# A change to a kernel

A Trainium2 kernel in raw Bass. Each change is traced through the code before it is run; then its result is given, and at the end why.

## The kernel

This version passes the check below. Parts that the changes do not touch are left out, as marked.

~~~python
from contextlib import ExitStack
import concourse.bass as bass
from concourse import mybir
F32 = mybir.dt.float32
I32 = mybir.dt.int32
U32 = mybir.dt.uint32
ALU = mybir.AluOpType
ACT = mybir.ActivationFunctionType
AX = mybir.AxisListType
P = 128
EPS = 1e-5
LAMBDA = 0.01
NEG = -3.0e38
def decoder_layer(nc, x, ctx_in, W_q, W_k, W_v, W_o, W_down, W_upk, W_upv, xWv, xbv, xWo, xbo,
                  ln_g, ln_b, router, eg, eb, W1, b1, W2, b2, Wo, bo, out):
    B, S, D = x.shape
    assert S == P and D == P
    H = 16
    HD = D // H
    DL = W_down.shape[1]
    HALF = H // 2
    E, _, HID = W1.shape
    CH = HID // P
    GH = 32 // HD
    GRP = H // GH
    SCALE = float(D) ** -0.5
    TILE = 2 * P
    N = B * S
    TILES = 2 * N // TILE + E - 1
    MAXT = N // TILE
# ... lines 31 to 36 stand in the diff
    KIMG_H = HD * GH * S + S
    KIMG = H * KIMG_H
    kimg = nc.dram_tensor("key_image", [2, KIMG], F32)
    with ExitStack() as es:
        def sb(name, shape, dt=F32):
            return es.enter_context(nc.sbuf_tensor(name, shape, dt))
        def sem(name):
            return es.enter_context(nc.semaphore(name))
# ... lines 45 to 51 left out
        ones = sb("ones", [P, P])
# ... lines 53 to 99 left out
        iota_e = sb("iota_e", [P, E])
        oh = sb("oh", [P, 2, 2, E])
        both = sb("both", [P, E])
        cum = sb("cum", [P, E])
        rnk = sb("rnk", [P, 2, 2, E])
# ... lines 105 to 112 stand in the diff
        ps_m = es.enter_context(nc.psum_tensor("ps_m", [P, 3, 4, P], F32))
        mix_v, mix_s = ps_a[:, 0:S], ps_a[:, S:2 * S]
# ... lines 115 to 117 left out
        m2e, late_o = ps_m[:, 2, 2, 2 * E:3 * E], ps_m[:, 2, 3, :]
        ld_w = sem("ld_w"); ld_k = sem("ld_k"); ld_x = sem("ld_x"); ld_c = sem("ld_c"); ld_p = sem("ld_p"); ld_e = sem("ld_e")
        cst = sem("cst"); rcst = sem("rcst"); su_v = sem("su_v"); su_p = sem("su_p"); su_a = sem("su_a")
        filled = sem("filled"); scattered = sem("scattered")
        x_trans = sem("x_trans"); xT_ready = sem("xT_ready")
        q_done = sem("q_done"); k_done = sem("k_done"); q_ready = sem("q_ready"); k_ready = sem("k_ready")
        k_clear = sem("k_clear"); zeroed = sem("zeroed"); k_stored = sem("k_stored")
        k_spread = [sem("k_spread0"), sem("k_spread1")]
        v_done = sem("v_done"); v_ready = sem("v_ready")
        scored = sem("scored"); decayed = sem("decayed"); maxed0 = sem("maxed0"); maxed1 = sem("maxed1")
        shifted = sem("shifted"); exped0 = sem("exped0"); exped1 = sem("exped1")
        p_trans = [sem(f"p_trans{i}") for i in range(4)]; pT_ready = [sem(f"pT_ready{i}") for i in range(4)]
        mixed = sem("mixed"); decayq = [sem(f"decayed{i}") for i in range(4)]
        sums_inv = sem("sums_inv"); attT_ready = sem("attT_ready"); projected = sem("projected")
        stat1 = sem("stat1"); mean1 = sem("mean1"); eps1 = sem("eps1"); rstd1 = sem("rstd1"); x1_ready = sem("x1_ready"); x1b_ready = sem("x1b_ready")
        c_trans = sem("c_trans"); cT_ready = sem("cT_ready"); vp_done = sem("vp_done"); vpT_ready = sem("vpT_ready")
        gram = sem("gram"); gm_ready = sem("gm_ready"); gmax_ready = sem("gmax_ready"); gexp = sem("gexp")
        ginv = sem("ginv"); gA_ready = sem("gA_ready")
        o_done = sem("o_done"); oT_ready = sem("oT_ready"); x_out = sem("x_out")
        stat2 = sem("stat2"); mean2 = sem("mean2"); eps2 = sem("eps2"); nm_ready = sem("nm_ready"); nm1_ready = sem("nm1_ready"); gained = sem("gained"); scaled = sem("scaled"); rstd2 = sem("rstd2"); x2_ready = sem("x2_ready")
        xc_ready = sem("xc_ready"); xf_ready = sem("xf_ready")
        stat4 = sem("stat4"); mean4 = sem("mean4"); eps4 = sem("eps4"); rstd4 = sem("rstd4"); xhat_ready = sem("xhat_ready")
        f_trans = sem("f_trans"); fT_ready = sem("fT_ready"); routed = sem("routed")
# ... lines 141 to 147 stand in the diff
        def ever(b):
            return 0 <= b < B
        def upto(eng, s, b):
# ... lines 151 to 160 stand in the diff
        w1t = sb("w1t", [P, 2, HID]); w2t = sb("w2t", [P, 2, HID]); wot = sb("wot", [P, 2, CH, D])
        xst = sb("xst", [P, 2, 2, RW])
        mine = sb("mine", [P, 2]); dest = sb("dest", [P, TILES, 2], U32)
        prt = sb("prt", [P, 3, PRM]); bot = sb("bot", [P, 3, D])
        xg = sb("xg", [P, 2, TILE])
        x2c = sb("x2c", [P, CH, TILE]); sil = sb("sil", [P, CH, TILE]); hid = sb("hid", [P, 2, CH, TILE])
        yt = sb("yt", [P, 2, 2, D])
        w_in = [sem("w_in0"), sem("w_in1")]; wo_in = [sem("wo_in0"), sem("wo_in1")]; s_in = [sem("s_in0"), sem("s_in1")]
        p_in = sem("p_in"); b_in = sem("b_in"); s_trans = sem("s_trans"); xg_ready = sem("xg_ready")
        up = sem("up"); biased = sem("biased"); clipped = sem("clipped"); silued = sem("silued")
        gated = sem("gated"); hid_ready = sem("hid_ready"); down = sem("down"); y_sum = sem("y_sum")
        y_ready = sem("y_ready"); y_out = sem("y_out")
        own = sem("own"); aimed = sem("aimed")
# ... lines 174 to 176 left out
        got = [sem(f"got{i}") for i in range(len(LOADS))]; stored = sem("stored")
        gates_ready = sem("gates_ready"); spread = sem("spread"); summed = sem("summed")
        stat5 = sem("stat5"); mean5 = sem("mean5"); rstd5 = sem("rstd5")
        nm5_ready = sem("nm5_ready"); fin_ready = sem("fin_ready")
# ... lines 181 to 186 left out
        ps_x2 = [t[:, 0:2, :].rearrange("p a b -> p (a b)") for t in banks]
        ps_x1 = [t[:, 2:4, :].rearrange("p a b -> p (a b)") for t in banks]
        def ps_y(n):
            return ps_m[:, 1 if n < MIXED else n % 2, 0:2, :].rearrange("p a b -> p (a b)")
        def ps_x(n):
            return ps_t[:, 0, 0:TILE] if n == 0 else ps_a[:, 0:TILE]
# ... lines 193 to 198 stand in the diff
            @block.sync
            def _(sp):
# ... lines 201 to 208 left out
                sp.dma_start(bo_row[:, :], xbo.rearrange("(a n) -> a n", a=1).to_broadcast([P, D])).then_inc(ld_p, 16)
                sp.dma_start(gain_row[:, :], ln_g.rearrange("(a n) -> a n", a=1).to_broadcast([P, D])).then_inc(ld_p, 16)
                sp.dma_start(offset_row[:, :], ln_b.rearrange("(a n) -> a n", a=1).to_broadcast([P, D])).then_inc(ld_p, 16)
                sp.dma_start(router_w[:, :], router).then_inc(ld_p, 16)
                def spread_keys(b):
# ... lines 214 to 216 left out
                    sp.dma_start(bass.AP(img.tensor, img.offset, [[KIMG_H, H], [GH * S, HD], [1, S]]),
# ... lines 218 to 220 left out
                    sp.dma_start(kbd[:, b % 3, :, :].rearrange("p j s -> p (j s)"),
                                 bass.AP(img.tensor, img.offset, [[GH * KIMG_H, P // 32], [GH * S, 32], [1, GH * S]])
                                 ).then_inc(k_spread[b % 2], 16)
                sp.wait_ge(k_clear, 32)
                for b in range(B):
# ... lines 226 to 228 left out
                    if b % 4 == 2 and b + 2 < B:
                        n = b + 2
# ... lines 231 to 237 stand in the diff
                    if i + 2 == FULL:
# ... lines 239 to 245 stand in the diff
                        down_one = expert(i)
                    if has(i, -2):
# ... lines 248 to 255 stand in the diff
                        before(sp, up, CH * (n - 1))
                        sp.dma_start(w2t[:, q, :], W2[up_one].rearrange("a d h -> (a d) h")).then_inc(w_in[q], 16)
                        sp.dma_start(w1t[:, q, :], W1[up_one].rearrange("a d h -> (a d) h")).then_inc(w_in[q], 16)
                    if has(i, 0):
                        before(sp, down, CH * (i - 1))
# ... lines 261 to 267 stand in the diff
                                 ).then_inc(got[i], 16)
                for t in range(0, B, 2):
# ... lines 270 to 273 left out
            def _(pool):
                pool.memset(ident[:, :], 0.0).then_inc(cst, 1)
                pool.wait_ge(cst, 1)
                pool.affine_select(out=ident[:, :], in_=ident[:, :], compare_op=ALU.not_equal, fill=1.0,
                                   base=0, pattern=[[-1, P]], channel_multiplier=1).then_inc(cst, 1)
                pool.iota(setup[:, 7, :].bitcast(I32), pattern=[[-1, P]], base=0, channel_multiplier=1).then_inc(cst, 1)
                pool.memset(blkneg[:, :, :], 0.0).then_inc(cst, 1)
                pool.wait_ge(cst, 4)
                pool.affine_select(out=blkneg[:, :, :], in_=blkneg[:, :, :], compare_op=ALU.is_ge, fill=NEG,
                                   base=0, pattern=[[-HD, H], [0, HD]], channel_multiplier=1).then_inc(cst, 1)
                pool.wait_ge(cst, 5)
                pool.affine_select(out=blkneg[:, :, :], in_=blkneg[:, :, :], compare_op=ALU.is_ge, fill=NEG,
                                   base=HD - 1, pattern=[[HD, H], [0, HD]], channel_multiplier=-1).then_inc(cst, 1)
# ... lines 287 to 291 left out
                pool.memset(ones[:, :], 1.0).then_inc(rcst, 1)
                pool.memset(fill[:, :, :], 0.0).then_inc(rcst, 1)
                pool.iota(iota_i[:, 0:B], pattern=[[1, B]], base=N, channel_multiplier=B).then_inc(rcst, 1)
                c = B
                pool.iota(iota_i[:, c:c + 2], pattern=[[1, 2]], base=2 * N, channel_multiplier=2).then_inc(rcst, 1)
                pool.iota(iota_i[:, c + 2:c + 2 + E], pattern=[[1, E]], base=0, channel_multiplier=0).then_inc(rcst, 1)
# ... lines 298 to 305 stand in the diff
                                   base=-1, pattern=[[1, P]], channel_multiplier=-1).then_inc(rcst, 1)
                pool.tensor_copy(xhat[:, :, D], iota_i[:, 0:B]).then_inc(rcst, 1)
# ... lines 308 to 316 stand in the diff
                    before(pool, x1_ready, b)
                    pool.tensor_tensor(rs1[:, :], mv1[:, 1:2], eps_col[:, 0:1], ALU.add).then_inc(eps1, 1)
                    pool.wait_ge(eps1, b + 1)
                    pool.tensor_tensor(rs1[:, :], rs1[:, :], mhalf[:, 0:1], ALU.pow).then_inc(rstd1, 1)
                def rstd2_of(b):
# ... lines 322 to 324 left out
                    pool.tensor_tensor(rs2[:, :], shift2[:, :], mv2[:, 1:2].to_broadcast([P, 2]), ALU.add).then_inc(eps2, 1)
                    pool.wait_ge(eps2, b + 1)
                    pool.tensor_tensor(rs2[:, :], rs2[:, :], mhalf[:, 0:2], ALU.pow).then_inc(rstd2, 1)
                def rstd4_of(b):
                    pool.wait_ge(mean4, b + 1)
                    before(pool, xhat_ready, b)
                    pool.tensor_tensor(rs4[:, :], mv4[:, 1:2], eps_col[:, 0:1], ALU.add).then_inc(eps4, 1)
                    pool.wait_ge(eps4, b + 1)
                    pool.tensor_tensor(rs4[:, :], rs4[:, :], mhalf[:, 0:1], ALU.pow).then_inc(rstd4, 1)
                def shift(b):
                    slot = 2 * (b % 2) + 1
                    pool.wait_ge(maxed1, b + 1)
                    pool.tensor_tensor(sc[:, slot], sc[:, slot], rowmax[:, slot, :].unsqueeze(2).to_broadcast([P, HALF, S]),
                                       ALU.add).then_inc(shifted, 1)
                def biased_sum(b):
# ... lines 340 to 343 left out
                    pool.tensor_tensor(x1b[:, :], x1[:, b % 2, :], bo_row[:, :], ALU.add).then_inc(x1b_ready, 1)
                def router_rows(b):
# ... lines 346 to 351 left out
                    pool.tensor_tensor(xc[:, b % 2, :], xc[:, b % 2, :], rs2[:, 1:2].to_broadcast([P, D]),
                                       ALU.mult).then_inc(scaled, 1)
                    pool.wait_ge(scaled, b + 1)
                    pool.tensor_tensor(xf[:, b % 2, :], xc[:, b % 2, :], offset_row[:, :], ALU.add).then_inc(xf_ready, 1)
                def choices(b):
# ... lines 357 to 359 left out
                    pool.tensor_tensor(both[:, :], oh[:, b % 2, 0, :], oh[:, b % 2, 1, :], ALU.add).then_inc(both_ready, 1)
# ... lines 361 to 363 left out
                def count(b):
                    pool.wait_ge(ranked, b + 1)
                    pool.wait_ge(both_ready, b + 1)
                    pool.tensor_tensor(cum[:, :], cum[:, :], both[:, :], ALU.add).then_inc(cum_ready, 1)
# ... lines 368 to 370 left out
                def scatter(b):
# ... lines 372 to 378 left out
                    for k in range(2):
                        pool.indirect_dma_start(xs_dram[:, :], bass.IndirectOffsetOnAxis(ap=pos[:, b, k:k + 1], axis=0),
                                                xhat[:, b, :], None).then_inc(scattered, 16)
                def expert_step(i):
                    par = i % 2
                    beside(i, 0)
                    if has(i, -1):
                        n = i + 1
                        if n == 0:
                            pool.wait_ge(rt_tab, 1)
# ... lines 389 to 395 stand in the diff
                        before(pool, y_sum, n - 2)
                        pool.tensor_copy(bot[:, n % 3, :],
                                         bo_rows[:, bass.ds(e, 1), :].rearrange("p a n -> p (a n)")).then_inc(b_in, 1)
                    beside(i, 1)
                    if has(i, 2):
# ... lines 401 to 408 stand in the diff
                def beside(i, place_):
                    if (i, place_) == (0, 1): rstd4_of(B - 4); choices(B - 5); tag(B - 5)
# ... lines 411 to 413 left out
                    if (i, place_) == (2, 0): rstd2_of(B - 2); count(B - 5)
# ... lines 415 to 417 left out
                    if (i, place_) == (5, 0): rstd2_of(B - 1); count(B - 4)
# ... lines 419 to 421 left out
                    if (i, place_) == (6, 2): count(B - 3)
                    if (i, place_) == (7, 1): choices(B - 2); tag(B - 2); place(B - 3)
                    if (i, place_) == (7, 2): scatter(B - 3); count(B - 2)
                    if (i, place_) == (8, 1): choices(B - 1); tag(B - 1); place(B - 2)
                    if (i, place_) == (8, 2): scatter(B - 2)
                    if (i, place_) == (9, 0): count(B - 1)
                    if (i, place_) == (9, 2): place(B - 1); scatter(B - 1)
                for s in range(first_step, B + 1):
# ... lines 430 to 435 left out
                    if ever(s - 6): count(s - 6)
# ... lines 437 to 441 left out
                    if s == -1:
                        pool.wait_ge(k_spread[0], 16)
                        for e in range(E):
                            pool.dma_start(xs_dram[e * N:e * N + TILE, :].rearrange("(p a) d -> p a d", a=2),
                                           fill[:, :, :]).then_inc(filled, 16)
                    if s == 0:
# ... lines 448 to 454 left out
                                               b2[:, P * c:P * c + P].rearrange("e (p a) -> p e a", a=1)).then_inc(ld_e, 16)
                        pool.dma_start(bo_rows[:, :, :],
# ... lines 457 to 463 stand in the diff
                    pool.tensor_tensor(rs5[:, two], mv5[:, two, 1], eps_col[:, 0:2], ALU.add).then_inc(eps5, 1)
                    pool.wait_ge(eps5, u + 1)
                    pool.tensor_tensor(rs5[:, two], rs5[:, two], mhalf[:, 0:2], ALU.pow).then_inc(rstd5, 1)
            @block.tensor
            def _(pe):
# ... lines 469 to 558 left out
                def ranks(s):
# ... lines 560 to 563 left out
                    if b == 0:
                        pe.wait_ge(rcst, 16)
# ... lines 566 to 570 left out
                    pe.matmul(m2d, earlier[:, :], both[:, :], start=True, stop=False)
                    pe.matmul(m2d, ones[:, :], cum[:, :], start=False, stop=True).then_inc(ranked, 1)
# ... lines 573 to 580 left out
                def score(b, pair):
# ... lines 582 to 589 left out
                    for i in range(2):
                        rows = slice(32 * (2 * pair + i), 32 * (2 * pair + i) + 32)
# ... lines 592 to 612 left out
                def mix_sums(b):
                    if b == 0:
                        pe.wait_ge(picked, 1)
# ... lines 616 to 620 left out
                def all_counts():
                    pe.wait_ge(cum_ready, B)
                    pe.wait_ge(rank_read, B)
                    pe.matmul(m2e, ones[:, :], cum[:, :], start=True, stop=True).then_inc(rt_cnt, 1)
                def p_up(i, c, par):
# ... lines 626 to 628 left out
                    if i > 0:
                        pe.wait_ge(gated, CH * (i - 1) + c + 1)
                    elif c < 3:
# ... lines 632 to 641 stand in the diff
                    if c == 0:
                        pe.wait_ge(wo_in[par], 8 * (i - par) + 16)
# ... lines 644 to 646 left out
                        elif i < MIXED:
                            pe.wait_ge(y_sum, i)
                        elif i == MIXED:
# ... lines 650 to 656 stand in the diff
                def rows(n):
                    par = n % 2
                    pe.wait_ge(s_in[par], 8 * (n - par) + 16)
                    if n == 0:
                        pe.wait_ge(pT_ready[2], B)
                    elif n == 1:
# ... lines 663 to 669 stand in the diff
                    if (i, c) == (0, 0): trans_f(B + 1); trans_c(B + 1)
                    if (i, c) == (0, 1): gram_of(B + 1); logits(B + 1); vp(B + 1)
# ... lines 672 to 726 left out
                for i in range(TILES + 1):
                    expert_step(i)
                pe.wait_ge(y_sum, TILES)
# ... lines 730 to 738 left out
            def _(act):
# ... lines 740 to 822 left out
                def norm1(b):
# ... lines 824 to 827 left out
                    act.activation(x1[:, b % 2, :], m0a, ACT.Identity, bias=nm1[:, 0:1], scale=rs1[:, 0:1]).then_inc(x1_ready, 1)
                def norm4(b):
                    act.wait_ge(xf_ready, b + 1)
                    act.wait_ge(nm_ready, b + 1)
                    act.activation(xhat[:, b, 0:D], xf[:, b % 2, :], ACT.Identity, bias=nm4[:, 0:1],
# ... lines 833 to 854 left out
                    act.activation(gate2[:, :], gate1[:, :], ACT.Exp).then_inc(rt_exp, 1)
                def bias(i, c, par):
# ... lines 857 to 868 stand in the diff
                    if (i, place) == (0, 3): gram_exp(B - 2)
                    if (i, place) == (0, 4): second_weights(B - 2)
# ... lines 871 to 884 left out
                def expert_step(i):
# ... lines 886 to 893 left out
                    if has(i, 0):
                        bias(i, 1, par)
                        if i >= FULL:
                            diagonals(i - FULL)
# ... lines 898 to 923 left out
                for i in range(TILES + 1):
# ... lines 925 to 931 left out
            def _(dve):
# ... lines 933 to 1009 left out
                def centred(b):
                    dve.wait_ge(mean2, b + 1)
                    if b == 0:
                        dve.wait_ge(ld_p, 16 * 5)
                        dve.tensor_scalar(gain_row[:, :], gain_row[:, :], (1.0 + EPS) ** -0.5, None, ALU.mult).then_inc(gained, 1)
                        dve.wait_ge(gained, 1)
                    before(dve, xf_ready, b - 1)
                    dve.scalar_tensor_tensor(out=xc[:, b % 2, :], in0=m2a, scalar=mv2[:, 0:1], in1=gain_row[:, :],
                                             op0=ALU.subtract, op1=ALU.mult).then_inc(xc_ready, 1)
                def norm2(b):
                    dve.wait_ge(rstd2, b + 1)
                    dve.tensor_scalar(xall[:, b, :], m2a, mv2[:, 0:1], rs2[:, 0:1],
                                      ALU.subtract, ALU.mult).then_inc(x2_ready, 1)
# ... lines 1023 to 1030 left out
                def shift4(b):
                    dve.wait_ge(rstd4, b + 1)
                    before(dve, xhat_ready, b)
                    dve.scalar_tensor_tensor(out=nm4[:, :], in0=mv4[:, 0:1], scalar=-1.0, in1=rs4[:, :],
                                             op0=ALU.mult, op1=ALU.mult).then_inc(nm_ready, 1)
# ... lines 1036 to 1043 left out
                def one_hot(b):
                    dve.wait_ge(logits_read, b + 1)
                    before(dve, both_ready, b - 1)
                    if b == 0:
                        dve.wait_ge(rcst, 16)
                    dve.tensor_tensor(oh[:, b % 2, :, :], iota_e[:, :].unsqueeze(1).to_broadcast([P, 2, E]),
                                      idx[:, b % 2, 0:2].unsqueeze(2).to_broadcast([P, 2, E]),
                                      ALU.is_equal).then_inc(oh_ready, 1)
                def own_rank(b):
# ... lines 1053 to 1056 left out
                    dve.tensor_tensor(rnk[:, b % 2, :, :], oh[:, b % 2, :, :],
                                      m2d.unsqueeze(1).to_broadcast([P, 2, E]), ALU.mult).then_inc(rank_read, 1)
                def row_of(b):
                    dve.wait_ge(rank_read, b + 1)
                    before(dve, pos_ready, b - 1)
                    dve.tensor_reduce(row_f[:, b % 2, :], rnk[:, b % 2, :, :], AX.X, ALU.add).then_inc(row_ready, 1)
                count = [0]
                def link(ins):
                    count[0] += 1
                    ins.then_inc(rt, 1)
                    dve.wait_ge(rt, count[0])
                def early_counts():
                    dve.wait_ge(ranked, EARLY + 1)
                    upto(dve, x_out, EARLY + 3)
# ... lines 1071 to 1085 stand in the diff
                    link(dve.tensor_scalar(lowest[:, :], base[:, :], -float(TILE), None, ALU.mult))
                    link(dve.scalar_tensor_tensor(out=lowest[:, :], in0=iota_e[:, :], scalar=float(N), in1=lowest[:, :],
                                                  op0=ALU.mult, op1=ALU.add))
# ... lines 1089 to 1097 stand in the diff
                    link(dve.tensor_scalar(used[:, :], base[:, :], -1.0, float(FULL), ALU.mult, ALU.add))
                    link(dve.scalar_tensor_tensor(out=used[:, :], in0=used[:, :], scalar=0.0, in1=ntiles[:, :],
                                                  op0=ALU.max, op1=ALU.min))
# ... lines 1101 to 1139 stand in the diff
                    dve.wait_ge(top_ready, B)
                    dve.tensor_tensor(gate1[:, :], top[:, :, 1], top[:, :, 0], ALU.subtract).then_inc(rt_gap, 1)
                def gates():
                    dve.wait_ge(rt_exp, 1)
                    link(dve.tensor_scalar(gate1[:, :], gate2[:, :], 1.0, None, ALU.add))
                    link(dve.reciprocal(gate1[:, :], gate1[:, :]))
# ... lines 1146 to 1183 stand in the diff
                    if (i, place) == (0, 4): shift4(B - 4); gram_inv(B - 2)
                    if (i, place) == (1, 1): stats1(B - 1); aggr1(B - 1); stats4(B - 3); aggr4(B - 3)
# ... lines 1186 to 1203 left out
                    if (i, place) == (9, 2): row_of(B - 1)
                    if (i, place) == (9, 5): gates_gap()
# ... lines 1206 to 1214 stand in the diff
                    if has(i, 2):
                        sum_y(i - 2, par)
# ... lines 1217 to 1263 left out
                for i in range(TILES + 2):
# ... lines 1265 to 1272 left out
                def last_shift(u):
                    two = slice(2 * u, 2 * u + 2)
                    dve.wait_ge(rstd5, u + 1)
                    dve.scalar_tensor_tensor(out=nm5[:, two], in0=mv5[:, two, 0], scalar=-1.0, in1=rs5[:, two],
                                             op0=ALU.mult, op1=ALU.mult).then_inc(nm5_ready, 1)
# ... lines 1278 to 1304 left out
~~~

## The check

Each version is built for the chip and then run in the instruction-level simulator with its race detector on. The run must end, and the outputs must be finite and agree with the reference within bounds. A version can fail by a data race, a semaphore race, a deadlock, NaN or inf, wrong values, a read of memory that it has not written, or a refusal by the build. The simulator fills memory that was never written with NaN and refuses most reads of bytes that still belong to an earlier tile.

## Change 1, to the kernel above

~~~diff
--- before.py
+++ after.py
@@ -31,6 +31,11 @@
     RW = D + 2
     EARLY = B - 9
     FULL = (2 * P * EARLY - E * (TILE - 1)) // TILE
+    FULLS = 2 * N // TILE
+    LATE = FULLS - FULL
+    kind = [2] * (FULL + LATE - 2 * (E - 1)) + [2, 2, 1] * (E - 1)
+    assert len(kind) == TILES and sum(kind) * P == 2 * N + (E - 1) * P
+    entry = [(0 if kind[n] == 2 else FULLS) + kind[:n].count(kind[n]) for n in range(TILES)]
     PRM = 2 + 2 * CH
     xs_dram = nc.dram_tensor("expert_in", [E * N, RW], F32)
     ys_dram = nc.dram_tensor("expert_out", [2 * N + TILE, D], F32)
@@ -105,8 +110,8 @@
         row_f = sb("row_f", [P, 2, 2])
         pos = sb("pos", [P, B, 2], U32)
         fill = sb("fill", [P, 2, RW])
-        thr = sb("thr", [P, MAXT]); tile_no = sb("tile_no", [P, TILES])
-        iota_i = sb("iota_i", [P, B + 2 + 2 * E + MAXT + TILES], I32)
+        thr = sb("thr", [P, 2 * MAXT]); tile_no = sb("tile_no", [P, TILES])
+        iota_i = sb("iota_i", [P, B + 2 + 2 * E + 2 * MAXT + TILES], I32)
         ps_s = es.enter_context(nc.psum_tensor("ps_s", [P, 2, 4, S], F32))
         ps_t = es.enter_context(nc.psum_tensor("ps_t", [P, 2, 512], F32))
         ps_a = es.enter_context(nc.psum_tensor("ps_a", [P, 512], F32))
@@ -141,7 +146,7 @@
         top_ready = sem("top_ready"); logits_read = sem("logits_read"); oh_ready = sem("oh_ready")
         both_ready = sem("both_ready"); ranked = sem("ranked"); cum_ready = sem("cum_ready")
         rank_read = sem("rank_read"); row_ready = sem("row_ready"); pos_ready = sem("pos_ready"); tagged = sem("tagged")
-        eps5 = sem("eps5"); picked = sem("picked")
+        line_ends = sem("line_ends"); eps5 = sem("eps5"); picked = sem("picked")
         def before(eng, s, v):
             if v > 0:
                 eng.wait_ge(s, v)
@@ -151,10 +156,13 @@
             before(eng, s, min(b, B - 1) + 1)
         first_step = -2
         gate1 = sb("gate1", [P, B]); gate2 = sb("gate2", [P, B])
-        cnt = sb("cnt", [P, E]); need = sb("need", [P, E, MAXT])
+        cnt = sb("cnt", [P, E]); need = sb("need", [P, E, 2 * MAXT])
         ntiles = sb("ntiles", [P, E]); used = sb("used", [P, E]); tile_end = sb("tile_end", [P, E]); base = sb("base", [P, E])
-        lowest = sb("lowest", [P, E]); highest = sb("highest", [P, E])
-        begun = sb("begun", [P, TILES, E]); work = sb("work", [1, 2, TILES, E])
+        lowest = sb("lowest", [P, E])
+        halved = sb("halved", [P, 2, E]); over = sb("over", [P, E]); row0 = sb("row0", [P, E])
+        fbase = sb("fbase", [P, E + 1]); hbase = sb("hbase", [P, E + 1])
+        line = sb("line", [P, 2, 2, E + 2]); rise = sb("rise", [P, 2, 2, E + 1])
+        begun = sb("begun", [P, TILES, E + 1]); work = sb("work", [1, 2, TILES, E + 1])
         ecol = sb("ecol", [P, TILES]); texp = sb("texp", [1, TILES], I32)
         srow_f = sb("srow_f", [1, 2, TILES]); srow = sb("srow", [1, TILES], I32)
         rt = sem("rt"); rt_gap = sem("rt_gap"); rt_exp = sem("rt_exp"); rt_cnt = sem("rt_cnt"); rt_tab = sem("rt_tab")
@@ -193,6 +201,8 @@
         def tiles(step, first, last):
             for i in range(first, last + 1):
                 step(i, i % 2)
+        def outs(n):
+            return 16 * sum(kind[:n])
         def has(i, lag):
             return 0 <= i - lag < TILES
         with nc.Block() as block:
@@ -231,7 +241,7 @@
                         sp.dma_start(xall[:, n:n + 4, :], x[n:n + 4].rearrange("b s d -> s b d")).then_inc(ld_x, 16)
                         sp.dma_start(call[:, n:n + 4, :], ctx_in[n:n + 4].rearrange("b s d -> s b d")).then_inc(ld_c, 16)
                 def expert(n):
-                    return bass.ds(sp.value_load(texp[0:1, n:n + 1], min_val=0, max_val=E - 1), 1)
+                    return bass.ds(sp.value_load(texp[0:1, entry[n]:entry[n] + 1], min_val=0, max_val=E - 1), 1)
                 def step(i, par):
                     if i + 2 == 0:
                         sp.wait_ge(scattered, 32 * EARLY)
@@ -239,7 +249,8 @@
                         sp.wait_ge(rt_tab, 4)
                         sp.wait_ge(scattered, 32 * B)
                     if has(i, -2):
-                        first = sp.value_load(srow[0:1, i + 2:i + 3], min_val=0, max_val=E * N - TILE)
+                        k = entry[i + 2]
+                        first = sp.value_load(srow[0:1, k:k + 1], min_val=0, max_val=E * N - P * kind[i + 2])
                     if has(i, -1):
                         up_one = expert(i + 1)
                     if has(i, 0):
@@ -248,8 +259,9 @@
                         n = i + 2
                         before(sp, s_trans, n - 1)
                         before(sp, aimed, n - 1)
-                        sp.dma_start(xst[:, par, :, :],
-                                     xs_dram[bass.ds(first, TILE), :].rearrange("(p a) d -> p a d", a=2)).then_inc(s_in[par], 16)
+                        sp.dma_start(xst[:, par, 0:kind[n], :],
+                                     xs_dram[bass.ds(first, P * kind[n]), :].rearrange("(p a) d -> p a d", a=kind[n])
+                                     ).then_inc(s_in[par], 16)
                     if has(i, -1):
                         n = i + 1
                         q = 1 - par
@@ -261,7 +273,7 @@
                         sp.dma_start(wot[:, par, :, :], Wo[down_one].rearrange("a (c p) d -> (a p) c d", c=CH)).then_inc(wo_in[par], 16)
                 sp.wait_ge(rt_tab, 2)
                 tiles(step, -2, TILES - 1)
-                sp.wait_ge(y_out, 32 * TILES)
+                sp.wait_ge(y_out, outs(TILES))
                 for i, (t, n) in enumerate(LOADS):
                     sp.dma_start(g12[:, :, t:t + n, :],
                                  ys_dram[0:2 * N, :].rearrange("(k p b) d -> p k b d", k=2, p=P)[:, :, t:t + n, :]
@@ -298,8 +310,8 @@
                 pool.iota(iota_i[:, c + 2 + E:c + 2 + 2 * E], pattern=[[N // P, E]], base=0,
                           channel_multiplier=0).then_inc(rcst, 1)
                 c = B + 2 + 2 * E
-                pool.iota(iota_i[:, c:c + MAXT], pattern=[[TILE, MAXT]], base=0, channel_multiplier=0).then_inc(rcst, 1)
-                pool.iota(iota_i[:, c + MAXT:c + MAXT + TILES], pattern=[[1, TILES]], base=0,
+                pool.iota(iota_i[:, c:c + 2 * MAXT], pattern=[[P, 2 * MAXT]], base=0, channel_multiplier=0).then_inc(rcst, 1)
+                pool.iota(iota_i[:, c + 2 * MAXT:c + 2 * MAXT + TILES], pattern=[[1, TILES]], base=0,
                           channel_multiplier=0).then_inc(rcst, 1)
                 pool.wait_ge(rcst, 8)
                 pool.affine_select(out=earlier[:, :], in_=ones[:, :], compare_op=ALU.is_ge, fill=0.0,
@@ -308,9 +320,14 @@
                 pool.tensor_copy(fill[:, :, D], iota_i[:, B:B + 2]).then_inc(rcst, 1)
                 pool.memset(fill[:, :, D + 1], -1.0).then_inc(rcst, 1)
                 pool.tensor_copy(iota_e[:, :], iota_i[:, B + 2:B + 2 + E]).then_inc(rcst, 1)
+                pool.memset(fbase[:, 0:1], 0.0)
+                pool.memset(hbase[:, 0:1], 0.0)
+                pool.memset(line[:, :, :, 0:1], 0.0)
+                pool.memset(line[:, 0, :, E + 1:E + 2], 2.0 * E * N)
+                pool.memset(line[:, 1, :, E + 1:E + 2], float((E - 1) * N)).then_inc(line_ends, 1)
                 pool.tensor_copy(cum[:, :], iota_i[:, B + 2 + E:B + 2 + 2 * E]).then_inc(rcst, 1)
-                pool.tensor_copy(thr[:, :], iota_i[:, c:c + MAXT]).then_inc(rcst, 1)
-                pool.tensor_copy(tile_no[:, :], iota_i[:, c + MAXT:c + MAXT + TILES]).then_inc(rcst, 1)
+                pool.tensor_copy(thr[:, :], iota_i[:, c:c + 2 * MAXT]).then_inc(rcst, 1)
+                pool.tensor_copy(tile_no[:, :], iota_i[:, c + 2 * MAXT:c + 2 * MAXT + TILES]).then_inc(rcst, 1)
                 pool.wait_ge(rcst, 16)
                 def rstd1_of(b):
                     pool.wait_ge(mean1, b + 1)
@@ -389,7 +406,7 @@
                             pool.wait_ge(ld_e, 16 * (3 + 2 * CH))
                         if n == FULL:
                             pool.wait_ge(rt_tab, 3)
-                        e = pool.value_load(texp[0:1, n:n + 1], min_val=0, max_val=E - 1)
+                        e = pool.value_load(texp[0:1, entry[n]:entry[n] + 1], min_val=0, max_val=E - 1)
                         before(pool, gated, CH * (n - 2))
                         pool.tensor_copy(prt[:, n % 3, :],
                                          params[:, bass.ds(e, 1), :].rearrange("p a n -> p (a n)")).then_inc(p_in, 1)
@@ -401,8 +418,8 @@
                         n = i - 2
                         pool.wait_ge(y_ready, n + 1)
                         pool.wait_ge(aimed, n + 1)
-                        before(pool, y_out, 32 * n)
-                        for a in range(2):
+                        before(pool, y_out, outs(n))
+                        for a in range(kind[n]):
                             pool.indirect_dma_start(ys_dram[:, :], bass.IndirectOffsetOnAxis(ap=dest[:, n, a:a + 1], axis=0),
                                                     yt[:, par, a, :], None).then_inc(y_out, 16)
                     beside(i, 2)
@@ -457,7 +474,7 @@
                                        bo.rearrange("(a e) d -> a e d", a=1).to_broadcast([P, E, D])).then_inc(ld_e, 16)
                 for i in range(TILES + 2):
                     expert_step(i)
-                pool.wait_ge(y_out, 32 * TILES)
+                pool.wait_ge(y_out, outs(TILES))
                 for u in range(B // 2):
                     two = slice(2 * u, 2 * u + 2)
                     pool.wait_ge(mean5, 2 * u + 2)
@@ -632,10 +649,11 @@
                         pe.wait_ge((decayq[2], decayq[3], pT_ready[3])[c], B)
                     else:
                         pe.wait_ge(xg_ready, 1)
-                    pe.matmul(ps_x2[c], w2t[:, par, P * c:P * c + P],
-                              xg[:, par, :], start=True, stop=True)
-                    pe.matmul(ps_x1[c], w1t[:, par, P * c:P * c + P],
-                              xg[:, par, :], start=True, stop=True).then_inc(up, 1)
+                    w = P * kind[i]
+                    pe.matmul(ps_x2[c][:, 0:w], w2t[:, par, P * c:P * c + P],
+                              xg[:, par, 0:w], start=True, stop=True)
+                    pe.matmul(ps_x1[c][:, 0:w], w1t[:, par, P * c:P * c + P],
+                              xg[:, par, 0:w], start=True, stop=True).then_inc(up, 1)
                 def p_down(i, c, par):
                     if c % 2 == 0:
                         pe.wait_ge(hid_ready, 2 * i + c // 2 + 1)
@@ -650,7 +668,7 @@
                             pe.wait_ge(fT_ready, B)
                         else:
                             pe.wait_ge(y_sum, i - 1)
-                    for a in range(2):
+                    for a in range(kind[i]):
                         mm = pe.matmul(ps_y(i)[:, a * P:(a + 1) * P], hid[:, par, c, a * P:(a + 1) * P], wot[:, par, c, :],
                                        start=(c == 0 and a == 0), stop=(c == CH - 1), skip_group_check=True)
                     mm.then_inc(down, 1)
@@ -663,7 +681,7 @@
                         pe.wait_ge(attT_ready, B)
                     else:
                         pe.wait_ge(xg_ready, n)
-                    for a in range(2):
+                    for a in range(kind[n]):
                         mm = pe.transpose(ps_x(n)[:, a * P:(a + 1) * P], xst[:, par, a, 0:D], ident[:, :])
                     mm.then_inc(s_trans, 1)
                 def beside(i, c):
@@ -857,12 +875,14 @@
                     act.wait_ge(up, CH * i + c + 1)
                     if c % 2 == 0:
                         before(act, silued, 2 * (i - 1) + c // 2 + 1)
-                    act.activation(x2c[:, c, :], ps_x2[c], ACT.Identity,
+                    w = P * kind[i]
+                    act.activation(x2c[:, c, 0:w], ps_x2[c][:, 0:w], ACT.Identity,
                                    bias=prt[:, i % 3, 2 + CH + c:3 + CH + c]).then_inc(biased, 1)
                 def silu(i, h):
                     act.wait_ge(clipped, 2 * i + h + 1)
                     before(act, gated, CH * (i - 1) + 2 * h + 2)
-                    act.activation(sil[:, 2 * h:2 * h + 2, :], x2c[:, 2 * h:2 * h + 2, :], ACT.Silu).then_inc(silued, 1)
+                    w = P * kind[i]
+                    act.activation(sil[:, 2 * h:2 * h + 2, 0:w], x2c[:, 2 * h:2 * h + 2, 0:w], ACT.Silu).then_inc(silued, 1)
                 def beside(i, place):
                     if (i, place) == (0, 1): norm4(B - 5); copy_f(B - 5); copy_c(B - 2)
                     if (i, place) == (0, 2): copy_vp(B - 2)
@@ -1071,15 +1091,16 @@
                     link(dve.scalar_tensor_tensor(out=cnt[:, :], in0=iota_e[:, :], scalar=-float(N), in1=m2e,
                                                   op0=ALU.mult, op1=ALU.add))
                 def early_tiles():
+                    steps = thr[:, :].rearrange("p (k h) -> p k h", h=2)[:, 1:MAXT, 0]
                     link(dve.tensor_tensor(need[:, :, 1:MAXT], cnt[:, :].unsqueeze(2).to_broadcast([P, E, MAXT - 1]),
-                                           thr[:, 1:MAXT].unsqueeze(1).to_broadcast([P, E, MAXT - 1]), ALU.is_ge))
+                                           steps.unsqueeze(1).to_broadcast([P, E, MAXT - 1]), ALU.is_ge))
                     link(dve.tensor_reduce(ntiles[:, :], need[:, :, 1:MAXT], AX.X, ALU.add))
                     link(dve.tensor_tensor_scan(tile_end[:, :], ones[:, 0:E], ntiles[:, :], 0.0, ALU.mult, ALU.add))
                     link(dve.tensor_tensor(base[:, :], tile_end[:, :], ntiles[:, :], ALU.subtract))
                 def early_experts():
-                    link(dve.tensor_tensor(begun[:, 0:FULL, :], base[:, :].unsqueeze(1).to_broadcast([P, FULL, E]),
+                    link(dve.tensor_tensor(begun[:, 0:FULL, 0:E], base[:, :].unsqueeze(1).to_broadcast([P, FULL, E]),
                                            tile_no[:, 0:FULL].unsqueeze(2).to_broadcast([P, FULL, E]), ALU.is_le))
-                    link(dve.tensor_reduce(ecol[:, 0:FULL], begun[:, 0:FULL, :], AX.X, ALU.add))
+                    link(dve.tensor_reduce(ecol[:, 0:FULL], begun[:, 0:FULL, 0:E], AX.X, ALU.add))
                     link(dve.tensor_scalar(ecol[:, 0:FULL], ecol[:, 0:FULL], -1.0, None, ALU.add))
                     dve.tensor_copy(texp[:, 0:FULL], ecol[0:1, 0:FULL]).then_inc(rt_tab, 1)
                 def early_steps():
@@ -1089,9 +1110,9 @@
                     link(dve.tensor_tensor(cnt[:, 1:E], lowest[:, 1:E], lowest[:, 0:E - 1], ALU.subtract))
                     link(dve.tensor_copy(cnt[:, 0:1], lowest[:, 0:1]))
                 def early_rows():
-                    link(dve.tensor_tensor(work[:, 0, 0:FULL, :], begun[0:1, 0:FULL, :],
+                    link(dve.tensor_tensor(work[:, 0, 0:FULL, 0:E], begun[0:1, 0:FULL, 0:E],
                                            cnt[0:1, :].unsqueeze(1).to_broadcast([1, FULL, E]), ALU.mult))
-                    link(dve.tensor_reduce(srow_f[:, 0, 0:FULL], work[:, 0, 0:FULL, :], AX.X, ALU.add))
+                    link(dve.tensor_reduce(srow_f[:, 0, 0:FULL], work[:, 0, 0:FULL, 0:E], AX.X, ALU.add))
                     link(dve.scalar_tensor_tensor(out=srow_f[:, 0, 0:FULL], in0=tile_no[0:1, 0:FULL], scalar=float(TILE),
                                                   in1=srow_f[:, 0, 0:FULL], op0=ALU.mult, op1=ALU.add))
                     dve.tensor_copy(srow[:, 0:FULL], srow_f[:, 0, 0:FULL]).then_inc(rt_tab, 1)
@@ -1101,39 +1122,59 @@
                 REST = TILES - FULL
                 def late_counts():
                     dve.wait_ge(rt_cnt, 1)
-                    link(dve.scalar_tensor_tensor(out=cnt[:, :], in0=iota_e[:, :], scalar=-float(N), in1=m2e,
+                    dve.wait_ge(line_ends, 1)
+                    link(dve.tensor_scalar(row0[:, :], iota_e[:, :], float(N), None, ALU.mult))
+                    link(dve.tensor_tensor(cnt[:, :], m2e, row0[:, :], ALU.subtract))
+                    link(dve.scalar_tensor_tensor(out=line[:, 1, 0, 1:E + 1], in0=m2e, scalar=-float(TILE), in1=row0[:, :],
+                                                  op0=ALU.add, op1=ALU.max))
+                    link(dve.scalar_tensor_tensor(out=line[:, 1, 1, 1:E + 1], in0=m2e, scalar=-float(P), in1=row0[:, :],
+                                                  op0=ALU.add, op1=ALU.max))
+                    link(dve.tensor_tensor(need[:, :, :], cnt[:, :].unsqueeze(2).to_broadcast([P, E, 2 * MAXT]),
+                                           thr[:, :].unsqueeze(1).to_broadcast([P, E, 2 * MAXT]), ALU.is_gt))
+                    link(dve.tensor_reduce(halved[:, :, :], need[:, :, :].rearrange("p e (k h) -> p h e k", h=2), AX.X, ALU.add))
+                def late_tiles():
+                    link(dve.tensor_tensor(over[:, :], halved[:, 0, :], halved[:, 1, :], ALU.subtract))
+                    link(dve.tensor_tensor(ntiles[:, :], halved[:, 1, :], used[:, :], ALU.subtract))
+                    link(dve.tensor_tensor_scan(fbase[:, 1:E + 1], ones[:, 0:E], ntiles[:, :], 0.0, ALU.mult, ALU.add))
+                    link(dve.tensor_scalar(lowest[:, :], fbase[:, 0:E], -1.0, float(LATE), ALU.mult, ALU.add))
+                    link(dve.scalar_tensor_tensor(out=lowest[:, :], in0=lowest[:, :], scalar=0.0, in1=ntiles[:, :],
+                                                  op0=ALU.max, op1=ALU.min))
+                    link(dve.tensor_tensor(ntiles[:, :], ntiles[:, :], lowest[:, :], ALU.subtract))
+                    link(dve.scalar_tensor_tensor(out=over[:, :], in0=ntiles[:, :], scalar=2.0, in1=over[:, :],
                                                   op0=ALU.mult, op1=ALU.add))
-                    link(dve.tensor_tensor(need[:, :, :], cnt[:, :].unsqueeze(2).to_broadcast([P, E, MAXT]),
-                                           thr[:, :].unsqueeze(1).to_broadcast([P, E, MAXT]), ALU.is_gt))
-                    link(dve.tensor_reduce(ntiles[:, :], need[:, :, :], AX.X, ALU.add))
-                    link(dve.tensor_tensor(ntiles[:, :], ntiles[:, :], used[:, :], ALU.subtract))
-                def late_tiles():
-                    link(dve.tensor_tensor_scan(tile_end[:, :], ones[:, 0:E], ntiles[:, :], 0.0, ALU.mult, ALU.add))
-                    link(dve.tensor_tensor(base[:, :], tile_end[:, :], ntiles[:, :], ALU.subtract))
-                    link(dve.tensor_tensor(begun[:, 0:REST, :], base[:, :].unsqueeze(1).to_broadcast([P, REST, E]),
-                                           tile_no[:, 0:REST].unsqueeze(2).to_broadcast([P, REST, E]), ALU.is_le))
+                    link(dve.tensor_tensor_scan(hbase[:, 1:E + 1], ones[:, 0:E], over[:, :], 0.0, ALU.mult, ALU.add))
+                def late_experts():
+                    link(dve.tensor_scalar(base[:, 0:1], hbase[:, E - 1:E], -float(E - 2), 0.0, ALU.add, ALU.max))
+                    link(dve.tensor_tensor(fbase[:, E:E + 1], fbase[:, E:E + 1], base[:, 0:1], ALU.add))
+                    link(dve.tensor_tensor(begun[:, 0:LATE, :], fbase[:, :].unsqueeze(1).to_broadcast([P, LATE, E + 1]),
+                                           tile_no[:, 0:LATE].unsqueeze(2).to_broadcast([P, LATE, E + 1]), ALU.is_le))
+                    link(dve.tensor_tensor(begun[:, LATE:REST, :], hbase[:, :].unsqueeze(1).to_broadcast([P, E - 1, E + 1]),
+                                           tile_no[:, 0:E - 1].unsqueeze(2).to_broadcast([P, E - 1, E + 1]), ALU.is_le))
                     link(dve.tensor_reduce(ecol[:, FULL:TILES], begun[:, 0:REST, :], AX.X, ALU.add))
-                def late_experts():
-                    link(dve.tensor_scalar(ecol[:, FULL:TILES], ecol[:, FULL:TILES], -1.0, None, ALU.add))
+                    link(dve.tensor_scalar(ecol[:, FULL:TILES], ecol[:, FULL:TILES], -1.0, float(E - 1), ALU.add, ALU.min))
                     dve.tensor_copy(texp[:, FULL:TILES], ecol[0:1, FULL:TILES]).then_inc(rt_tab, 1)
-                    link(dve.tensor_tensor(lowest[:, :], used[:, :], base[:, :], ALU.subtract))
-                    link(dve.tensor_scalar(lowest[:, :], lowest[:, :], float(TILE), None, ALU.mult))
-                    link(dve.scalar_tensor_tensor(out=lowest[:, :], in0=iota_e[:, :], scalar=float(N), in1=lowest[:, :],
-                                                  op0=ALU.mult, op1=ALU.add))
-                def late_ends():
-                    link(dve.tensor_scalar(highest[:, :], cnt[:, :], -float(TILE), 0.0, ALU.add, ALU.max))
-                    link(dve.scalar_tensor_tensor(out=highest[:, :], in0=iota_e[:, :], scalar=float(N), in1=highest[:, :],
-                                                  op0=ALU.mult, op1=ALU.add))
-                def late_steps(k):
-                    line = (lowest, highest)[k]
-                    link(dve.tensor_tensor(cnt[:, 1:E], line[:, 1:E], line[:, 0:E - 1], ALU.subtract))
-                    link(dve.tensor_copy(cnt[:, 0:1], line[:, 0:1]))
-                    link(dve.tensor_tensor(work[:, k, 0:REST, :], begun[0:1, 0:REST, :],
-                                           cnt[0:1, :].unsqueeze(1).to_broadcast([1, REST, E]), ALU.mult))
-                    link(dve.tensor_reduce(srow_f[:, k, 0:REST], work[:, k, 0:REST, :], AX.X, ALU.add))
+                def late_starts():
+                    link(dve.tensor_tensor(ntiles[:, :], used[:, :], fbase[:, 0:E], ALU.subtract))
+                    link(dve.scalar_tensor_tensor(out=line[:, 0, 0, 1:E + 1], in0=ntiles[:, :], scalar=float(TILE),
+                                                  in1=row0[:, :], op0=ALU.mult, op1=ALU.add))
+                    link(dve.tensor_tensor(lowest[:, :], lowest[:, :], used[:, :], ALU.add))
+                    link(dve.scalar_tensor_tensor(out=lowest[:, :], in0=lowest[:, :], scalar=2.0, in1=hbase[:, 0:E],
+                                                  op0=ALU.mult, op1=ALU.subtract))
+                    link(dve.scalar_tensor_tensor(out=line[:, 0, 1, 1:E + 1], in0=lowest[:, :], scalar=float(P),
+                                                  in1=row0[:, :], op0=ALU.mult, op1=ALU.add))
+                def late_steps():
+                    link(dve.tensor_tensor(rise[:, :, :, :], line[:, :, :, 1:E + 2], line[:, :, :, 0:E + 1], ALU.subtract))
+                    for k, some in ((0, slice(0, LATE)), (1, slice(LATE, REST))):
+                        n = some.stop - some.start
+                        link(dve.tensor_tensor(work[:, :, some, :],
+                                               begun[0:1, some, :].unsqueeze(1).to_broadcast([1, 2, n, E + 1]),
+                                               rise[0:1, :, k, :].unsqueeze(2).to_broadcast([1, 2, n, E + 1]), ALU.mult))
                 def late_rows():
-                    link(dve.scalar_tensor_tensor(out=srow_f[:, 0, 0:REST], in0=tile_no[0:1, 0:REST], scalar=float(TILE),
-                                                  in1=srow_f[:, 0, 0:REST], op0=ALU.mult, op1=ALU.add))
+                    link(dve.tensor_reduce(srow_f[:, :, 0:REST], work[:, :, 0:REST, :], AX.X, ALU.add))
+                    link(dve.scalar_tensor_tensor(out=srow_f[:, 0, 0:LATE], in0=tile_no[0:1, 0:LATE], scalar=float(TILE),
+                                                  in1=srow_f[:, 0, 0:LATE], op0=ALU.mult, op1=ALU.add))
+                    link(dve.scalar_tensor_tensor(out=srow_f[:, 0, LATE:REST], in0=tile_no[0:1, 0:E - 1], scalar=float(P),
+                                                  in1=srow_f[:, 0, LATE:REST], op0=ALU.mult, op1=ALU.add))
                     dve.tensor_tensor(srow[:, FULL:TILES], srow_f[:, 0, 0:REST], srow_f[:, 1, 0:REST],
                                       ALU.min).then_inc(rt_tab, 1)
                 def gates_gap():
@@ -1146,38 +1187,42 @@
                     dve.tensor_tensor(gate2[:, :], gate2[:, :], gate1[:, :], ALU.mult).then_inc(gates_ready, 1)
                 def clip(i, h):
                     dve.wait_ge(biased, CH * i + 2 * h + 2)
-                    dve.tensor_scalar(x2c[:, 2 * h:2 * h + 2, :], x2c[:, 2 * h:2 * h + 2, :], 20.0, -20.0,
+                    two = x2c[:, 2 * h:2 * h + 2, 0:P * kind[i]]
+                    dve.tensor_scalar(two, two, 20.0, -20.0,
                                       ALU.min, ALU.max).then_inc(clipped, 1)
                 def gate(i, h, par):
                     dve.wait_ge(silued, 2 * i + h + 1)
                     before(dve, down, CH * (i - 2) + 2 * h + 2)
+                    w = P * kind[i]
                     for c in (2 * h, 2 * h + 1):
-                        dve.scalar_tensor_tensor(out=hid[:, par, c, :], in0=ps_x1[c], scalar=prt[:, i % 3, 2 + c:3 + c],
-                                                 in1=sil[:, c, :], op0=ALU.add, op1=ALU.mult).then_inc(gated, 1)
+                        dve.scalar_tensor_tensor(out=hid[:, par, c, 0:w], in0=ps_x1[c][:, 0:w],
+                                                 scalar=prt[:, i % 3, 2 + c:3 + c], in1=sil[:, c, 0:w], op0=ALU.add, op1=ALU.mult).then_inc(gated, 1)
                     dve.wait_ge(gated, CH * i + 2 * h + 2)
-                    both = hid[:, par, 2 * h:2 * h + 2, :]
+                    both = hid[:, par, 2 * h:2 * h + 2, 0:w]
                     dve.tensor_scalar(both, both, 1e4, -1e4, ALU.min, ALU.max).then_inc(hid_ready, 1)
                 def sum_y(i, par):
                     dve.wait_ge(down, CH * i + CH)
                     dve.wait_ge(b_in, i + 1)
-                    before(dve, y_out, 32 * (i - 1))
-                    dve.tensor_tensor(yt[:, par, :, :], ps_y(i).rearrange("p (a d) -> p a d", a=2),
-                                      bot[:, i % 3, :].unsqueeze(1).to_broadcast([P, 2, D]), ALU.add).then_inc(y_sum, 1)
+                    before(dve, y_out, outs(i - 1))
+                    a = kind[i]
+                    dve.tensor_tensor(yt[:, par, 0:a, :], ps_y(i)[:, 0:a * D].rearrange("p (a d) -> p a d", a=a),
+                                      bot[:, i % 3, :].unsqueeze(1).to_broadcast([P, a, D]), ALU.add).then_inc(y_sum, 1)
                     dve.wait_ge(y_sum, i + 1)
-                    dve.tensor_scalar(yt[:, par, :, :], yt[:, par, :, :], 1e4, -1e4,
+                    dve.tensor_scalar(yt[:, par, 0:a, :], yt[:, par, 0:a, :], 1e4, -1e4,
                                       ALU.min, ALU.max).then_inc(y_ready, 1)
                 def take_rows(n):
                     par = n % 2
                     dve.wait_ge(s_trans, n + 1)
                     dve.wait_ge(p_in, n + 1)
                     before(dve, up, CH * (n - 1))
-                    dve.tensor_scalar(xg[:, par, :], ps_x(n), prt[:, n % 3, 0:1], prt[:, n % 3, 1:2],
+                    a = kind[n]
+                    dve.tensor_scalar(xg[:, par, 0:a * P], ps_x(n)[:, 0:a * P], prt[:, n % 3, 0:1], prt[:, n % 3, 1:2],
                                       ALU.mult, ALU.add).then_inc(xg_ready, 1)
                     before(dve, aimed, n)
-                    dve.tensor_scalar(mine[:, :], xst[:, par, :, D + 1], ecol[:, n:n + 1], -float(N),
+                    dve.tensor_scalar(mine[:, 0:a], xst[:, par, 0:a, D + 1], ecol[:, entry[n]:entry[n] + 1], -float(N),
                                       ALU.is_equal, ALU.mult).then_inc(own, 1)
                     dve.wait_ge(own, n + 1)
-                    dve.tensor_tensor(dest[:, n, :], mine[:, :], xst[:, par, :, D], ALU.add).then_inc(aimed, 1)
+                    dve.tensor_tensor(dest[:, n, 0:a], mine[:, 0:a], xst[:, par, 0:a, D], ALU.add).then_inc(aimed, 1)
                 def beside(i, place):
                     if (i, place) == (0, 1): row_of(B - 6); stats4(B - 4); aggr4(B - 4)
                     if (i, place) == (0, 3): masked_gram(B - 2); best(B - 5); gram_max(B - 2); best_index(B - 5); one_hot(B - 5)
@@ -1206,9 +1251,8 @@
                     if (i, place) == (10, 1): late_counts()
                     if (i, place) == (10, 5): late_tiles()
                     if (i, place) == (11, 1): late_experts()
-                    if (i, place) == (11, 3): late_ends()
-                    if (i, place) == (11, 5): late_steps(0)
-                    if (i, place) == (12, 1): late_steps(1)
+                    if (i, place) == (11, 3): late_starts()
+                    if (i, place) == (11, 5): late_steps()
                     if (i, place) == (12, 2): late_rows()
                 def expert_step(i):
                     par = i % 2
~~~

### Trace

1. Hunks in order.
- Header: `FULLS`, `LATE`, `kind`, `entry`.
- `thr`, `need` and `iota_i` grow by MAXT-sized parts.
- New semaphore `line_ends`.
- New SBUF tensors `halved`, `over`, `row0`, `fbase`, `hbase`, `line`, `rise`; `begun` and `work` get E+1 columns; `highest` goes.
- `outs(n)` replaces `32 * n`.
- SP reads `texp` and `srow` through `entry` and loads `kind[n]` row groups.
- Pool: iota step P, five memsets, scatters per `kind`.
- PE, ACT and DVE: widths `P * kind[i]`.
- DVE: the late table is rebuilt in `late_counts`, `late_tiles`, `late_experts`, `late_starts`, `late_steps`, `late_rows`.

2. Sizes. FULL = (256(B-9) - 255E)//256 = B-9-E. B and E are not printed; B = 32, E = 8 serve as trial numbers. Then N = 4096, FULLS = 32, TILES = 39, FULL = 15, LATE = 17, REST = 24. `kind` has 18 twos and then seven times [2,2,1]: 39 entries, sum 71. 71*128 = 9088 = 8192 + 896, so the assert holds. `entry` is n for n < 20, entry[20] = 32, entry[38] = 38. The first narrow tile comes after FULL, so the early entries are untouched.

3. Are the thresholds right? `thr` is 0, 128, ..., 3968. The early code takes `[:, 1:MAXT, 0]`, which is 256, 512, ..., the old values. `iota_i` needs B+2+2E+2*MAXT+TILES columns and has them. The number of `rcst` increments is unchanged, so `pool.wait_ge(rcst, 16)` still counts every one.

4. Who writes the ends of `line`, `fbase` and `hbase` before DVE reads them? Pool issues four memsets without an increment; the fifth has `.then_inc(line_ends, 1)`. DVE has `dve.wait_ge(line_ends, 1)` in `late_counts`, before any read. Does the fifth one's increment cover the first four? The Trainium skill's GPSIMD reference says consecutive Pool instructions are not a barrier between cores, but an instruction completes only when all eight cores are done, and the TensorE page calls GPSIMD a strict FIFO per Q7. Each core thus finishes its share of the four before its share of the fifth. The regions are disjoint and no Pool instruction reads them. On the chip the order stands; a detector that wanted an increment on each would be the remaining doubt.

5. Counts. `cum` starts so that `m2e` = cnt + eN. `row0` = eN, `cnt` = m2e - row0. Each instruction has one PSUM input. The clamp lines are max(m2e-256, row0) and max(m2e-128, row0). `halved[0]` = ceil(cnt/256); `halved[1]` counts cnt > 256k+128. For cnt = 300: 2 and 1, so `over` = 1. For cnt = 400: 2 and 2, `over` = 0. The `need` view "p h e k" has three free dims, and its output [P, 2, E] agrees.

6. Do the slots suffice? The sum of ceil(cnt/128) is at most 64+7 = 71. If full tiles number 32 or more, the excess is turned into two halves each by `over = 2*ntiles + over`, and halves are at most 71-64 = 7. If fewer than 32 are full, `over` is at most one per expert, which gives 8 against 7 slots. Is the eighth lost? All eight with remainders in (0,128] means the remainders sum to at most 1024, and 256F + remainders = 8192 with 2F+8 <= 71, so F <= 31: a full slot is free. `base[:, 0:1]` = max(hbase[7]-6, 0) = 1, and `fbase[:, E]` grows by 1, so expert 7 owns that slot. Its start is clamped to cnt-256 or row0. The remainder is covered.

7. If hbase[7] = 7 with over_7 = 0, the extra tile repeats expert 7's last rows; when no slot is free it has no effect. `used` sums to FULL since at least 15 early tiles exist, and used_e <= floor(early/256) <= halved[1], so `ntiles` is not negative.

8. Starts by hand. Full: row0 + (used - fbase + n)*256. Half: row0 + (2(used+lowest) - hbase + n)*128. `lowest` still holds the granted slots in `late_starts`, since `late_experts` does not write it. Take cnt = 200 turned into two halves: starts 0 and min(128, 72) = 72, covering 0 to 199.

9. `rise` telescopes from line[0] = 0: m begun columns give line[m], and m = 9 gives index E+1. Start there is 2EN, clamp (E-1)N, so the min is (E-1)N. `ecol` is clamped to E-1, so weights and rows agree on expert 7. Bounds `E * N - P * kind` hold.

10. Could a load touch rows of `xs_dram` never written? Each start is at most cnt-256 (or cnt-128), otherwise row0, and the first TILE rows of each expert are filled. Filler destinations 2N+row stay below 2N+256. The repeated full tile at (E-1)N reads only filled or scattered rows. Within one scatter the rows are distinct, hence so are the indices.

11. Table ranges. `begun[:, 0:17]` uses `fbase`, `[:, 17:24]` uses `hbase`; `ecol[15:39]` then puts halves at 32..38, where `entry` looks. `work` products are [1,2,17,9] and [1,2,7,9], three free dims. The 24 results of `srow_f` are all written before the min.

12. Semaphores. `outs(20)` = 640, outs(21) = 656: tile 20 does one scatter of 16. Pool waits outs(n) before tile n, so repeated destinations are written in order, and SP's final wait matches outs(39) = 1136. `sum_y` waits outs(i-1), the last user of its `yt` slot. `s_in` still gets 16 per load.

13. Narrow tile 20: transpose a = 0, `xg` 0:128, up matmuls 128 wide, `x2c`, `sil`, `hid` 0:w, the down matmul with start at c = 0, `yt` 0:1. Each consumer reads only what its producer wrote, and `mm` is still defined. Each increment of these instructions stays one per former one.

14. Could the moved DVE work block? `late_rows` stays at (12, 2). SP loads tiles up to 14 before `rt_tab` 4, enough for DVE's tile 13. `texp` still gives increment 3 and `srow` 4. The `rt` chain orders each dependent pair, and `used` is read after the early pass wrote it. `m2e` gets three reads rather than one; the later PE writes to that bank are in left-out lines.

15. Space. Growth is about 1.6 KB per partition and one semaphore; the totals cannot be formed from printed lines.

16. Weighing. No wrong row, count or wait was found. The riskiest access is DVE's first use of `fbase[:, 0:1]` and the `line` ends, closed by `dve.wait_ge(line_ends, 1)` with per-core in-order Pool work. The forecast is a pass, with a small doubt over the unsignalled memsets and unseen totals.

Verdict before the run: it passes the check (chance of passing: 82 in 100).

### Result

The version deadlocked.

~~~text
DeadlockException: Deadlock detected!
simulate(): machine quiescent with 15 timeline(s) still parked — deadlock:
  Core 0: DVE waits for PL, PL waits for DVE.
  Core 0: DVE is stuck at I-16425 (TensorTensor, kernel.py:1208): y_out (Sem224) is 0 and must be >= 1120. PL I-3712 (DMACopy, kernel.py:423) would add 16, but comes 14 instructions after I-3676, where PL is stuck; 70 more instructions would add to it.
  Core 0: PL is stuck at I-3676 (EventSemaphore, just before kernel.py:342): mean2 (Sem169) is 30 and must be >= 31. DVE I-16436 (BNStatsAggregate, kernel.py:1029) would add 1, but comes 6 instructions after I-16425, where DVE is stuck; 1 more instruction would add to it.
  Core 0: PE is stuck at I-9435 (Matmult, kernel.py:672): y_sum (Sem222) is 0 and must be >= 1. DVE I-16425 (TensorTensor, kernel.py:1208) would add 1, but DVE is stuck at it; 38 more instructions would add to it.
  Core 0: ACT is stuck at I-12972 (EventSemaphore, just before kernel.py:759): f_trans (Sem184) is 28 and must be >= 29. PE I-9439 (Matmult, kernel.py:504) would add 1, but comes 3 instructions after I-9435, where PE is stuck; 3 more instructions would add to it.
  Core 0: SP is stuck at I-478 (EventSemaphore, just befo
~~~

## Trying a fix

DVE is parked in `sum_y` with y_out at 0 and 1120 required. For tile 0 the changed line `before(dve, y_out, outs(i - 1))` calls outs(-1). The new `16 * sum(kind[:n])` then slices `kind[:-1]`, every entry but the last. With the trial sizes that is 71 - 1 = 70 row groups, and 16 * 70 = 1120. The old `32 * (i - 1)` was -32, which `before` dropped. Pool's first scatter needs y_ready from this DVE work, and Pool is parked earlier still, on mean2, which the parked DVE should raise. PE waits for y_sum from the same instruction; the SP line is cut. A repair can make `outs` zero below tile 0. Doing so in `outs` covers every caller; the other printed calls pass 0 or more.

~~~diff
--- before.py
+++ after.py
@@ -203,5 +203,5 @@
                 step(i, i % 2)
         def outs(n):
-            return 16 * sum(kind[:n])
+            return 16 * sum(kind[:max(n, 0)])
         def has(i, lag):
             return 0 <= i - lag < TILES
~~~

Now outs(-1) is 0, so `before` emits no wait for tile 0; for n of 0 or more every count is as it was, and tile 2 is the first to wait, for 32. No memory or increment is added. The remaining risk is a fault behind the deadlock: the four Pool memsets without an increment, the three reads of `m2e`, or the late table's arithmetic, none of which this run confirms. A pass is more likely than not. Chance of passing: 80 in 100.

The patched version passed the check.

The run confirms that `max(n, 0)` ends the deadlock and that the rest of the change, unsignalled memsets included, passes as it stands; the patched version was not run on a chip. The patch cures the fault and gives up no overlap and no part of the change. In the forecast, "tile 2 is the first to wait" holds for `sum_y` only: Pool waits for 32 before it scatters tile 1. Clamping in `sum_y` alone would also do.

## Why change 1 failed

Two rules decide the case. A Python slice with a negative end counts from the end of the list, and a semaphore wait that can be met only by increments that depend on the waiter's later instructions can never be met. Before the change `if v > 0` in `before` protected the line, because the product carried its sign into the guard. Tile 0 is the first user of its `yt` slot, so no scatter need finish first. A chip would hang too (not run).

The trace in hindsight. Step 12 went wrong. It said "`sum_y` waits outs(i-1), the last user of its `yt` slot" and worked out `outs(20)`, `outs(21)` and `outs(39)`, but never put i = 0 into that line. The list that step 2 had summed to 71, cut by the printed `kind[:n]` with n = -1, gives the threshold at once, and the Pool wait on `y_ready` then shows the cycle.

Step 14 asked whether the moved DVE work could block and looked only at the late table. It passed over the first `sum_y`. Step 16's "No wrong row, count or wait was found" falls with step 12.

The doubt in steps 4 and 16 over the unsignalled memsets was no ground for failure here: the patched version keeps them and its detector run was clean. The trial numbers B = 32 and E = 8 agree with the message. 1120 shows only that 2B + E = 72. Pool's stop at `mean2` 31 comes before the first scatter, so it is likely in `rstd2_of(B - 2)`, whose wait stands in left-out lines; that gives B = 32.

To carry over. When a wait threshold computed by multiplication is replaced by a sum over a list slice, evaluate it at the first trip of every caller: a negative product is skipped by a `v > 0` guard, but a negative slice bound counts from the end and can give a large positive threshold.
